# A change to a kernel

A Trainium2 kernel in raw Bass. Each change is traced through the code before it is run; then its result is given, and at the end why.

## The reference

~~~python
import numpy as np
import jax
import jax.numpy as jnp
def _softmax(x, axis=-1):
    return jax.nn.softmax(x, axis=axis)
def _gelu(x):
    return jax.nn.gelu(x, approximate=True)
def _silu(x):
    return jax.nn.silu(x)
def _sigmoid(x):
    return jax.nn.sigmoid(x)
def _layernorm(x, axis=-1, eps=1e-05):
    m = jnp.mean(x, axis=axis, keepdims=True)
    v = jnp.var(x, axis=axis, keepdims=True)
    return (x - m) / jnp.sqrt(v + eps)
def _scatter_add(tgt, idx, src, axis=0):
    return tgt.at[idx].add(src)
def _segment_sum(src, seg, n):
    return jax.ops.segment_sum(src, seg, n)
kernel_name = 'mk_adj_preln_d2_adj_r2_67c38e'
def setup_inputs(seed: int=0):
    np.random.seed(seed)
    _w = jnp.asarray
    def _rec_inputs():
        import jax
        import jax.numpy as jnp
        _gk = jax.random.key(seed)
        x = -0.006082 + 1.001 * jax.random.normal(jax.random.fold_in(_gk, 1), (8192, 64), jnp.float32)
        _w = (1.0 + jnp.arange(8192, dtype=jnp.float32)) ** (-0.5)
        _w = _w / _w.mean()
        _pij = jnp.clip(0.000244141 * _w[:, None] * _w[None, :], 0.0, 1.0)
        _a = jax.random.uniform(jax.random.fold_in(_gk, 2), (8192, 8192)) < _pij
        adj = _a.astype(jnp.int32)
        return (x, adj)
    x, adj = _rec_inputs()
    def _L0_gnn_setup():
        import jax, jax.numpy as jnp
        import numpy as np
        ALPHA = 0.2
        NEG_INF = -9000000000000000.0
        key = jax.random.key(seed)
        k1, k2, k3, k4 = jax.random.split(key, 4)
        N, F_IN, F_OUT = (512, 64, 64)
        h = jax.random.normal(k1, (N, F_IN), dtype=jnp.float32)
        adj = jax.random.randint(k2, (N, N), 0, 2, dtype=jnp.int32)
        lim_W = 1.414 * np.sqrt(6.0 / (F_IN + F_OUT))
        W = jax.random.uniform(k3, (F_IN, F_OUT), minval=-lim_W, maxval=lim_W, dtype=jnp.float32)
        lim_a = 1.414 * np.sqrt(6.0 / (2 * F_OUT + 1))
        a = jax.random.uniform(k4, (2 * F_OUT, 1), minval=-lim_a, maxval=lim_a, dtype=jnp.float32)
        return {'h': h, 'adj': adj, 'W': W, 'a': a}
    _L0_gnn_all = _L0_gnn_setup()
    _L0_gnn_in = {k: v for k, v in _L0_gnn_all.items() if k in ('W', 'a')}
    del _L0_gnn_all
    def _L1_gnn_setup():
        import jax, jax.numpy as jnp
        import numpy as np
        ALPHA = 0.2
        MASK_VAL = -9000000000000000.0
        key = jax.random.key(seed)
        k1, k2, k3 = jax.random.split(key, 3)
        N, D = (4096, 64)
        h = jax.random.normal(k1, (N, D), dtype=jnp.float32)
        adj = jax.random.randint(k2, (N, N), 0, 2, dtype=jnp.int32)
        a = jax.random.normal(k3, (2 * D, 1), dtype=jnp.float32) * (1.414 / np.sqrt(D))
        return {'h': h, 'adj': adj, 'a': a}
    _L1_gnn_all = _L1_gnn_setup()
    _L1_gnn_in = {k: v for k, v in _L1_gnn_all.items() if k in ('a',)}
    del _L1_gnn_all
    return {'x': x, 'adj': adj, 'L0_gnn_W': _L0_gnn_in['W'], 'L0_gnn_a': _L0_gnn_in['a'], 'L1_gnn_a': _L1_gnn_in['a']}
def reference(x, adj, L0_gnn_W, L0_gnn_a, L1_gnn_a):
    import jax
    import jax.numpy as jnp
    def _L0_gnn_ref(h, adj, W, a):
        import jax, jax.numpy as jnp
        import numpy as np
        ALPHA = 0.2
        NEG_INF = -9000000000000000.0
        F_OUT = W.shape[1]
        Wh = h @ W
        a1, a2 = (a[:F_OUT, 0], a[F_OUT:, 0])
        e = (Wh @ a1)[:, None] + (Wh @ a2)[None, :]
        e = jax.nn.leaky_relu(e, negative_slope=ALPHA)
        scores = jnp.where(adj > 0, e, jnp.float32(NEG_INF))
        attention = jax.nn.softmax(scores, axis=1)
        h_prime = attention @ Wh
        return jax.nn.elu(h_prime)
    def _L1_gnn_ref(h, adj, a):
        import jax, jax.numpy as jnp
        import numpy as np
        ALPHA = 0.2
        MASK_VAL = -9000000000000000.0
        D = h.shape[1]
        wh1 = h @ a[:D, :]
        wh2 = h @ a[D:, :]
        e = wh1 + wh2.T
        e = jnp.where(e > 0, e, ALPHA * e)
        scores = jnp.where(adj > 0, e, MASK_VAL)
        attention = jax.nn.softmax(scores, axis=1)
        h_prime = attention @ h
        return jax.nn.relu(h_prime)
    h = jnp.maximum(_layernorm(x, axis=-1), 0.0)
    x = x + _L0_gnn_ref(h, adj, L0_gnn_W, L0_gnn_a)
    h = jnp.maximum(_layernorm(x, axis=-1), 0.0)
    x = x + _L1_gnn_ref(h, adj, L1_gnn_a)
    return x
_drawn_inputs = setup_inputs
def setup_inputs(seed=0):
    import zlib
    import numpy as np
    out = dict(_drawn_inputs(seed))
    spreads = {}
    factors = {}
    for name, (base, spread) in spreads.items():
        noise = np.random.default_rng([zlib.crc32(name.encode()), seed]).standard_normal(out[name].shape)
        drawn = base * np.exp(spread * noise) if base else spread * noise
        out[name] = jnp.asarray(drawn.astype(out[name].dtype))
    for name, factor in factors.items():
        out[name] = (out[name] * factor).astype(out[name].dtype)
    return out
~~~

## The kernel

This version passes the check below. Parts that the changes do not touch are left out, as marked.

~~~python
import concourse.bass as bass
from concourse import mybir
from contextlib import ExitStack
F32 = mybir.dt.float32
F16 = mybir.dt.float16
I32 = mybir.dt.int32
U32 = mybir.dt.uint32
I16 = mybir.dt.int16
ALU = mybir.AluOpType
ACT = mybir.ActivationFunctionType
AX = mybir.AxisListType
P = 128
ALPHA = 0.2
EPS = 1e-5
MASKED = -9.0e15
FLOOR = -1.0e15
BITS = 16
EXPONENT = 0x7F800000
OFFSET = 1 << 24
USED = -3.0e38
SEG = 4
RING = 4
HEAD_UNITS = [
# ... lines 24 to 26 left out
TAIL_UNITS = [(2, 2)]
HEAD = len(HEAD_UNITS)
LEVELS0, LEVELS_HEAD, LEVELS_TAIL = 5, 4, 3
def units_of(t):
    return HEAD_UNITS[t] if t < HEAD else TAIL_UNITS
def levels_of(t):
    return LEVELS0 if t == 0 else LEVELS_HEAD if t < HEAD else LEVELS_TAIL
def chunks_of(t):
    return sum(c for _, c in units_of(t))
def groups_of(t):
    return -(-chunks_of(t) // 4)
def segments_of(t):
    out, at = [], 0
    for u, (_, c) in enumerate(units_of(t)):
        for k in range(0, c, SEG):
            out.append((u, at + k, k * P, min(SEG, c - k)))
        at += c
    return out
def word_rounds_of(t):
    return sum(r for r, _ in (units_of(t)[:-1] if t == 0 else units_of(t)))
def take_steps(t):
    rounds, units, levels = word_rounds_of(t), len(units_of(t)), levels_of(t)
    best = 2 * units_of(t)[-1][0] - 1
    return 2 * rounds + 5 + 3 * levels - 2 + 1 + best + 4 + units + (units > 1)
def score_steps(t):
    return len(segments_of(t)) + (len(segments_of(t)) > 1)
class Tile:
    def __init__(self, t, i=0):
        def so_far(of, tiles=None, per_turn=RING):
            return sum(of(k) for k in (range(t) if tiles is None else tiles)) + i * (per_turn * of(t))
        self.static, self.t = t, i * RING + t
        self.par, self.ring = t % 2, t % RING
        self.pair = i * (RING // 2) + t // 2
        self.units, self.chunks, self.groups = units_of(t), chunks_of(t), groups_of(t)
        self.segments, self.levels = segments_of(t), levels_of(t)
        self.slots = 8 * sum(r for r, _ in self.units)
        self.chunk = so_far(chunks_of)
        self.unit = so_far(lambda k: len(units_of(k)))
        self.segment = so_far(lambda k: len(segments_of(k)))
        self.group = so_far(groups_of)
        self.group_static = sum(groups_of(k) for k in range(t))
        self.ring_chunks = so_far(chunks_of, range(t % RING, t, RING), 1)
        self.take_step = so_far(take_steps)
        self.score_step = so_far(score_steps)
    def groups_until(self, back):
        return self.group - sum(groups_of(k) for k in range(self.static - back + 1, self.static))
class Window:
    def __init__(self, s, i, tiles):
        self.s, self.i, self.tiles = s, i, tiles
    def back(self, k):
        return Tile(self.s - k, self.i) if 0 <= self.s - k < self.tiles else None
def each_step(eng, tiles, lag, step, start=0):
    first = -(-(HEAD + lag) // RING) * RING
# ... lines 80 to 86 left out
def gat_kernel(nc, x_d, adj_d, w_d, a0_d, a1_d, out_d):
    N, D = x_d.shape
    NT = N // P
    WORDS = N // BITS
    HALF = N // 2
    TAIL = NT - HEAD
    NCH = sum(chunks_of(t) for t in range(NT))
    NU = sum(len(units_of(t)) for t in range(NT))
    C0 = chunks_of(0)
    CMAX = max(chunks_of(t) for t in range(1, NT))
    KMAX = max(8 * r for t in range(NT) for r, _ in units_of(t))
    EMAX = P * max(c for t in range(NT) for _, c in units_of(t))
    SLOTS = Tile(0).slots
    BELOW = max((levels_of(0) - 1) * 8 * word_rounds_of(0),
                max(levels_of(t) * 8 * word_rounds_of(t) for t in range(1, NT)))
    R = D + 2
    RG = D + 1
    SZ = NT * D
    PIECES = 4
    PT = NT // PIECES
    table_d = [nc.dram_tensor(f"table{n}", (N, RG), F32, kind="Internal").ap() for n in range(2)]
    s2_d = [nc.dram_tensor(f"s2_{n}", (N, 1), F32, kind="Internal").ap() for n in range(2)]
    x1_d = nc.dram_tensor("x1_scratch", (P, SZ), F32, kind="Internal").ap()
    ctx = ExitStack()
    with ctx:
        def sb(name, shape, dt=F32):
            return ctx.enter_context(nc.sbuf_tensor(name, shape, dt))
        def sem(name):
            return ctx.enter_context(nc.semaphore(name))
        def by_tile(ap, width=D):
            return ap.rearrange("p (t d) -> p t d", d=width)
        adj = [sb(f"adj{b}", [P, N], I32) for b in range(2)]
# ... lines 119 to 122 left out
        x3 = by_tile(x_all[:, :])
        agg = sb("agg", [P, SZ])
        agg3 = by_tile(agg[:, :])
        big_scores = agg[:, SZ - C0 * P:SZ]
        identity = sb("identity", [P, P])
        weights = sb("weights", [P, BITS * P], F16)
        before = sb("before", [P, P])
        mean_of = sb("mean_of", [P, P])
        word_no = sb("word_no", [P, WORDS])
        edge_no = sb("edge_no", [P, KMAX + EMAX], I16)
        select = sb("select", [SEG, SEG * P])
        room = sb("room", [P, NU])
        eps = sb("eps", [P, 1])
        keys = sb("keys", [P, WORDS])
# ... lines 137 to 154 left out
        count_all = sb("count_all", [P, NU])
        first_all = sb("first_all", [P, NU])
        middle = sb("middle", [P, NU])
        half_count = sb("half_count", [P, NU])
        reach = sb("reach", [P, NU])
# ... lines 160 to 180 left out
        pair_a, pair_b = sb("pair_a", [P, 2 * D]), sb("pair_b", [P, 2 * D])
        pair_s = sb("pair_s", [P, 4])
        root2 = sb("root2", [P, 2])
        stats = sb("stats", [P, 2 * 6])
        aggr = sb("aggr", [P, 4])
# ... lines 186 to 198 left out
        def ps(name, shape):
            return ctx.enter_context(nc.psum_tensor(name, shape, F32))
# ... lines 201 to 205 left out
        consts, dve_c = sem("consts_made"), sem("dve_const_step")
# ... lines 207 to 213 left out
        gates = sem("gate")
# ... lines 215 to 217 left out
        pool_1, pool_2, pool_3 = sem("pool_sum_step"), sem("pool_x_step"), sem("pool_h_step")
# ... lines 219 to 221 left out
        pool_m = sem("reach_made")
        class Table:
            def __init__(self, n):
                def s(name):
                    return sem(f"{name}_t{n}")
                self.n, self.layer = n, {0: 0, 2: 0, 3: 1}[n]
                self.step, self.act, self.var, self.root, self.h = (
                    s("dve_step"), s("act_step"), s("var_made"), s("root_made"), s("h_made"))
                self.wT_ps, self.wT, self.wa_ps, self.wa = s("wT_ps"), s("wT"), s("wa_ps"), s("wa")
                self.hT_ps, self.hT, self.rows_ps, self.rows = s("hT_ps"), s("hT"), s("rows_ps"), s("rows")
                self.mean_ps, self.mean, self.stored = s("mean_ps"), s("mean"), s("stored")
        class Attention:
            def __init__(self, n):
                def s(name):
                    self.signals.append(sem(f"{name}_{n}"))
                    return self.signals[-1]
                self.n, self.signals = n, []
                self.index_copied, self.rows_in = s("index_copied"), [s(f"rows_in{r}") for r in range(RING)]
                self.s2T_turned, self.s2T_made, self.s2_spread = s("s2T_turned"), s("s2T_made"), s("s2_spread")
                self.slope_made, self.distance_made, self.s2_read = (
                    s("slope_made"), s("distance_made"), s("s2_read"))
                self.masked, self.dve, self.shifted, self.probs = (
                    s("masked"), s("dve_score_step"), s("shifted"), s("probs_made"))
                self.turned, self.turned_copied, self.group_summed = (
                    s("turned"), s("turned_copied"), s("group_summed"))
                self.copied = s("sums_copied")
        class Dense:
            def __init__(self, n, spare=None):
                def s(name):
                    return spare.signals.pop() if spare else sem(f"dense_{name}_{n}")
                self.n = n
                self.s2, self.adj, self.dve, self.shifted, self.probs = (
                    s("s2"), s("adj_in"), s("dve_step"), s("shifted"), s("probs"))
                self.turned, self.copied, self.summed, self.done = s("turned"), s("copied"), s("summed"), s("done")
                self.post, self.neg, self.exp, self.x_in, self.x_out = s("post"), s("neg"), s("exp"), s("x_in"), s("x_out")
        first_table, dense_tables = Table(0), [Table(2), Table(3)]
        layers = [Attention(0), Attention(1)]
        dense_layers = [Dense(0, layers[1]), Dense(1)]
        block = ctx.enter_context(nc.Block())
        class Steps:
            def __init__(self, eng, s, base=0):
                self.eng, self.s, self.base, self.n = eng, s, base, 0
            def inc(self, ins):
                self.n += 1
                ins.then_inc(self.s, 1)
            def wait(self):
                self.eng.wait_ge(self.s, self.base + self.n)
            def __call__(self, ins):
                self.inc(ins)
                self.wait()
        def gate(eng):
            eng.sem_inc(gates, 1)
        def col(ap, at, n=1):
            return ap[:, bass.ds(at, n)]
        def tiles_of(ap3, t, n=1):
            return ap3[:, bass.ds(t, n), :]
        def head_of(ap):
            return ap[0:HEAD * P, :].rearrange("(t p) d -> p t d", p=P)
        def tail_of(ap):
            return ap[HEAD * P:N, :].rearrange("(p t) d -> p t d", p=P)
        adj_head = adj_d[0:HEAD * P, :].rearrange("(t p) n -> t p n", p=P)
        adj_tail = adj_d[HEAD * P:N, :].rearrange("(p t) n -> t p n", p=P)
        def rows_dma(eng, to_dram, ap_d, ap3, s):
            for part, view in ((slice(0, HEAD), head_of(ap_d)), (slice(HEAD, NT), tail_of(ap_d))):
                a, b = (view, ap3[:, part, :]) if to_dram else (ap3[:, part, :], view)
                eng.dma_start(a, b).then_inc(s, 16)
        def scores_of(tile):
            return big_scores if tile.static == 0 else scores[tile.par][:, 0:tile.chunks * P]
        def place_of_group(tile, k):
            return (range(4 * k, min(4 * k + 4, tile.chunks)), probsT[(tile.group_static + k) % 2])
        @block.sync
        def _(sp):
            def load_tile(w):
# ... lines 295 to 301 left out
                if done and w.s % 2 == 0:
                    sp.wait_ge(row_made, done.pair + 1)
                    src = table3[:, bass.ds(done.t, 2), 0:RG]
                    if done.static < HEAD:
# ... lines 306 to 330 left out
            def step(w):
                load_tile(w)
                if w.s == 2:
                    sp.wait_ge(first_table.rows, NT // 4)
                    rows_dma(sp, True, table_d[0], table3[:, :, 0:RG], first_table.stored)
# ... lines 336 to 368 left out
        def _(pool):
            G = nc.gpsimd
            def make_consts():
                G.memset(identity[:, :], 0.0).then_inc(consts, 1)
                G.memset(before[:, :], 1.0).then_inc(consts, 1)
                pool.wait_ge(consts, 2)
                G.affine_select(out=identity[:, :], in_=identity[:, :], compare_op=ALU.not_equal, fill=1.0,
                                base=0, pattern=[[-1, P]], channel_multiplier=1).then_inc(consts, 1)
                G.affine_select(out=before[:, :], in_=before[:, :], compare_op=ALU.is_gt, fill=0.0,
                                base=0, pattern=[[1, P]], channel_multiplier=-1).then_inc(consts, 1)
                G.iota(word_no[:, :], [[1, WORDS]], base=-OFFSET, channel_multiplier=0,
                       allow_small_or_imprecise_dtypes=True).then_inc(consts, 1)
                G.iota(edge_no[:, :], [[1, KMAX + EMAX]], base=-KMAX, channel_multiplier=0,
                       allow_small_or_imprecise_dtypes=True).then_inc(consts, 1)
                G.memset(h_sum[:, :], 0.0).then_inc(consts, 1)
            def gather(L, cur):
                if cur.static >= RING:
                    pool.wait_ge(L.group_summed, cur.groups_until(RING))
                G.tensor_copy(index[cur.ring][:, 0:cur.chunks], col(index_all, cur.chunk, cur.chunks)
                              ).then_inc(L.index_copied, 1)
                pool.wait_ge(L.index_copied, cur.t + 1)
                gate(pool)
                for c in range(cur.chunks):
                    G.indirect_dma_start(
                        rows[cur.ring][:, c * RG:(c + 1) * RG], None, table_d[L.n],
                        bass.IndirectOffsetOnAxis(ap=index[cur.ring][:, c:c + 1], axis=0)
                    ).then_inc(L.rows_in[cur.ring], 16)
            def reach_of(cur):
                n = len(cur.units)
                count = col(count_all, cur.unit, n)
                pool.wait_ge(firsts, cur.t + 1)
                G.tensor_scalar(col(half_count, cur.unit, n), count, -0.5, 0.5, ALU.mult, ALU.add
                                ).then_inc(pool_m, 1)
                G.tensor_scalar(col(reach, cur.unit, n), count, 0.5, -0.25, ALU.mult, ALU.add
                                ).then_inc(pool_m, 1)
                pool.wait_ge(pool_m, cur.t * 3 + 2)
                G.tensor_tensor(col(middle, cur.unit, n), col(half_count, cur.unit, n),
                                col(first_all, cur.unit, n), ALU.subtract).then_inc(pool_m, 1)
            def sums(a):
                c = Steps(pool, pool_1, a.pair * 3)
                wide = (P, 2, D)
                r = a.ring
                pool.wait_ge(recs, a.pair + 1)
                if a.static >= 2:
                    pool.wait_ge(pool_3, a.pair * 9)
                G.tensor_tensor(by_tile(pair_a[:, :]), acc3[:, r:r + 2, :],
                                rec[:, :].unsqueeze(2).to_broadcast(wide), ALU.mult).then_inc(pool_1, 1)
                G.tensor_tensor(by_tile(pair_b[:, :]), no_edge[:, :].unsqueeze(2).to_broadcast(wide),
                                mean_row[0][:, :].unsqueeze(1).to_broadcast(wide), ALU.mult
                                ).then_inc(pool_1, 1)
                c.n = 2
                c.wait()
                c(G.tensor_tensor(pair_a[:, :], pair_a[:, :], pair_b[:, :], ALU.add))
                G.tensor_scalar(pair_b[:, :], pair_a[:, :], 0.0, None, ALU.min).then_inc(neg_made, 1)
            def residual(a):
                c = Steps(pool, pool_2, a.pair * 3)
                pool.wait_ge(exp_made, a.pair + 1)
                c.inc(G.tensor_scalar(pair_b[:, :], pair_b[:, :], -1.0, None, ALU.add))
                c(G.tensor_scalar(pair_a[:, :], pair_a[:, :], 0.0, None, ALU.max))
                c(G.tensor_tensor(pair_a[:, :], pair_a[:, :], pair_b[:, :], ALU.add))
                G.tensor_tensor(tiles_of(x3, a.t, 2), by_tile(pair_a[:, :]), tiles_of(x3, a.t, 2), ALU.add
                                ).then_inc(x1_made, 1)
            def normal(a):
                c = Steps(pool, pool_3, a.pair * 9)
                v, z = pair_s[:, 0:2], pair_s[:, 2:4]
                var = aggr[:, :].rearrange("p (t v) -> p t v", v=2)[:, :, 1]
                pool.wait_ge(root_made, a.pair + 1)
                c.inc(G.tensor_scalar(v, var, EPS, None, ALU.add))
                c(G.tensor_tensor(z, root2[:, :], root2[:, :], ALU.mult))
                c(G.tensor_tensor(z, z, v, ALU.mult))
                c(G.tensor_scalar(z, z, -0.5, 1.5, ALU.mult, ALU.add))
                c(G.tensor_tensor(z, z, root2[:, :], ALU.mult))
                for k in range(2):
                    c.inc(G.tensor_scalar(pair_a[:, k * D:(k + 1) * D], x3[:, bass.ds(a.t + k, 1), :],
                                          aggr[:, 2 * k:2 * k + 1], z[:, k:k + 1], ALU.subtract, ALU.mult))
                c.wait()
                c(G.tensor_scalar(pair_a[:, :], pair_a[:, :], 0.0, None, ALU.max))
                G.tensor_copy(table3[:, bass.ds(a.t, 2), 0:D], by_tile(pair_a[:, :])).then_inc(h_made, 1)
                c(G.tensor_tensor(h_sum[:, :], h_sum[:, :], pair_a[:, :], ALU.add))
            def step(w):
                if w.back(1):
                    reach_of(w.back(1))
                cur = w.back(2)
                if cur:
                    pool.wait_ge(indexed, cur.t + 1)
                    gather(layers[0], cur)
                if w.s % 2 == 0 and w.back(8):
                    normal(w.back(8))
                if w.s % 2 == 0 and w.back(6):
                    sums(w.back(6))
                if w.s % 2 and w.back(7):
                    residual(w.back(7))
            def step2(w):
                if w.back(0):
                    gather(layers[1], w.back(0))
            make_consts()
            pool.wait_ge(first_table.stored, 32)
            each_step(pool, NT, 8, step)
            pool.wait_ge(flag_made, 1)
            dense = pool.value_load(flag[0:1, 0:1], min_val=0, max_val=1)
            with pool.If(dense < 1):
                pool.wait_ge(pair_out, NT // 2 * 16)
                each_step(pool, NT, RING, step2)
        @block.scalar
        def _(act):
            A = nc.scalar
            def roots(B, k, n):
                at = slice(k * (NT // n), (k + 1) * (NT // n))
                act.wait_ge(B.var, k + 1)
                A.activation(stat[:, NT:2 * NT][:, at], stat[:, 0:NT][:, at], ACT.Ln, bias=eps[:, :]
                             ).then_inc(B.act, 1)
# ... lines 480 to 482 left out
            def turn_weights(B):
                act.wait_ge(B.wT_ps, 1)
                A.copy(wT[:, :], sum_ps[0:D, 0:D]).then_inc(B.wT, 1)
                act.wait_ge(B.wa_ps, 1)
                A.copy(w_sb[:, D:R], sum_ps[0:D, 64:66]).then_inc(B.wa, 1)
            def make_table(B, quads):
                for q in quads:
                    act.wait_ge(B.hT_ps, q + 1)
                    if q >= 2:
                        act.wait_ge(B.rows_ps, q - 1)
                    A.copy(hT[q % 2][:, :], hT_ps[q % 2][0:D, :]).then_inc(B.hT, 1)
                    act.wait_ge(B.rows_ps, q + 1)
                    four = slice(4 * q, 4 * q + 4)
                    if B.layer == 0:
                        A.copy(table3[:, four, :], by_tile(rows_ps[q % 2][:, 0:4 * R], R)).then_inc(B.rows, 1)
                    else:
                        A.copy(table3[:, four, D:R], by_tile(rows_ps[q % 2][:, 0:8], 2)).then_inc(B.rows, 1)
            def mean(B):
                act.wait_ge(B.mean_ps, 1)
                A.copy(mean_row[B.layer][:, :], sum_ps[:, 0:D]).then_inc(B.mean, 1)
            def cast(cur, h):
                if h == 0:
                    act.wait_ge(adj_in[cur.par], cur.pair * 16 + 16)
                    if cur.static >= 2:
                        act.wait_ge(counted, cur.t - 1)
                if cur.static >= 1:
                    act.wait_ge(packs, cur.t * 2 - 1 + h)
                gate(act)
                A.activation(signs[h][:, :], adj[cur.par][:, h * HALF:(h + 1) * HALF], ACT.Sign,
                             accum_out=degree[cur.par][:, h:h + 1]).then_inc(casts, 1)
            def probs(L, t):
                act.wait_ge(L.shifted, t.t + 1)
                if t.static >= RING:
                    if L.n == 0:
                        act.wait_ge(recs, t.pair - 1)
                    else:
                        act.wait_ge(out_pairs, t.pair - 1)
                gate(act)
                sc = scores_of(t)
                A.activation(sc, sc, ACT.Exp, bias=shift[t.par][:, :],
                             accum_out=den[:, t.ring:t.ring + 1]).then_inc(L.probs, 1)
            def copy_s2(L, t, k):
                n = t.segments[k][3]
                act.wait_ge(L.s2T_turned, t.segment + (k + 1))
                A.copy(s2T[0:n, :], s2T_ps[0:n, 0:P]).then_inc(L.s2T_made, 1)
            def slopes(L, t, k):
                u, c0, e0, n = t.segments[k]
                g, w = t.segment + k, n * P
                if t.static or k:
                    act.wait_ge(L.masked, g)
                act.wait_ge(L.s2_spread, g + 1)
                gate(act)
                A.activation(slope[:, 0:w], s2_ps[:, 0:w], ACT.Identity, bias=col(s1_slope[L.n], t.t),
                             scale=ALPHA).then_inc(L.slope_made, 1)
                A.activation(mask[:, 0:w], edge_no[:, KMAX + e0:KMAX + e0 + w], ACT.Abs,
                             bias=col(middle, t.unit + u)).then_inc(L.distance_made, 1)
            def copy_turned(L, t):
                for k in range(t.groups):
                    chunks, buffer = place_of_group(t, k)
                    n = len(chunks) * P
                    act.wait_ge(L.turned, t.group + (k + 1))
                    if t.group_static + k >= 2:
                        act.wait_ge(L.group_summed, t.group + k - 1)
                    gate(act)
                    A.copy(buffer[:, 0:n], turned_ps[:, 0:n]).then_inc(L.turned_copied, 1)
            def step(w):
                L = layers[0]
                cur, t3, t4 = w.back(0), w.back(3), w.back(4)
                if t4:
                    probs(L, t4)
                if cur and w.s:
                    cast(cur, 0)
                if t3:
                    copy_s2(L, t3, 0)
                if cur and w.s:
                    cast(cur, 1)
                if t3:
                    act.wait_ge(pool_m, t3.t * 3 + 3)
                    gate(act)
                    slopes(L, t3, 0)
                    for k in range(1, len(t3.segments)):
                        copy_s2(L, t3, k)
                        slopes(L, t3, k)
                if t4:
                    copy_turned(L, t4)
                if w.s % 2 == 0 and w.back(6):
                    a = w.back(6)
                    act.wait_ge(neg_made, a.pair + 1)
                    A.activation(pair_b[:, :], pair_b[:, :], ACT.Exp).then_inc(exp_made, 1)
                if w.s % 2 and w.back(7):
                    a = w.back(7)
                    act.wait_ge(var_made, a.pair + 1)
                    if a.static >= 2:
                        act.wait_ge(pool_3, a.pair * 9)
                    gate(act)
                    A.activation(root2[:, :], aggr[:, :].rearrange("p (t v) -> p t v", v=2)[:, :, 1],
                                 ACT.Ln, bias=eps[:, :]).then_inc(act_r, 1)
                    act.wait_ge(act_r, a.pair + 1)
                    A.activation(root2[:, :], root2[:, :], ACT.Exp, scale=-0.5).then_inc(root_made, 1)
            def step2(w):
                L = layers[1]
                cur, t1 = w.back(0), w.back(1)
                if cur:
                    copy_s2(L, cur, 0)
                if t1:
                    probs(L, t1)
                if cur:
                    slopes(L, cur, 0)
                    for k in range(1, len(cur.segments)):
                        copy_s2(L, cur, k)
                        slopes(L, cur, k)
                if t1:
                    copy_turned(L, t1)
            def dense_attend(L):
                with act.Fori(0, NT) as i:
                    act.wait_ge(L.shifted, i + 1)
                    gate(act)
                    A.activation(dense_scores, dense_scores, ACT.Exp, bias=shift[0][:, :],
                                 accum_out=den[:, 0:1]).then_inc(L.probs, 1)
            act.preload_act_table_set("natural_log_exp_and_others")
            B = first_table
# ... lines 604 to 640 left out
        def _(dve):
            V = nc.vector
            def make_consts():
# ... lines 644 to 646 left out
                at = 0
                for t in range(HEAD):
                    for _, chunks in units_of(t):
                        c.inc(V.memset(room[:, at:at + 1], float(chunks * P)))
                        at += 1
                c.inc(V.memset(room[:, at:NU], float(TAIL_UNITS[0][1] * P)))
                dve.wait_ge(consts, 7)
                c.inc(V.tensor_copy(select[:, :].rearrange("k (c p) -> k c p", p=P),
                                    identity[0:SEG, 0:SEG].unsqueeze(2).to_broadcast((SEG, SEG, P))))
                for b in range(BITS):
                    c.inc(V.tensor_scalar(weights[:, b * P:(b + 1) * P], identity[:, :], float(1 << b),
                                          None, ALU.mult))
                c.wait()
                return c.n
            def normalise(B, k, n, src3, centred3, square3, out3):
# ... lines 662 to 670 left out
                c(V.tensor_reduce(var, square, AX.X, ALU.add))
                V.tensor_scalar(var, var, 1.0 / D, None, ALU.mult).then_inc(B.var, 1)
                dve.wait_ge(B.var, k + 1)
                c(V.tensor_scalar(mean, var, EPS, None, ALU.add))
                dve.wait_ge(B.root, k + 1)
# ... lines 676 to 777 left out
            def score(L, cur):
                c = Steps(dve, L.dve, cur.score_step)
                sc = scores_of(cur)
                for k, (u, c0, e0, n) in enumerate(cur.segments):
# ... lines 782 to 791 left out
                    dve.wait_ge(L.s2_read, g + 1)
                    c.wait()
                    gate(dve)
                    V.tensor_tensor_reduce(
# ... lines 796 to 803 left out
                if cur.static >= 2:
                    dve.wait_ge(L.probs, cur.t - 1)
                V.tensor_scalar(shift[cur.par][:, :], m, -1.0, None, ALU.mult).then_inc(L.shifted, 1)
                dve.wait_ge(L.shifted, cur.t + 1)
                assert c.n == score_steps(cur.static) - 0, (cur.static, c.n)
            def copy_sum(L, t):
                dve.wait_ge(L.group_summed, t.group + t.groups)
                if L.n == 0 and t.static >= RING:
                    dve.wait_ge(neg_made, t.pair - 1)
                V.tensor_copy(acc3[:, t.ring:t.ring + 1, :], sum_ps[:, 0:D].unsqueeze(1)
                              ).then_inc(L.copied, 1)
            def reciprocals(a, s, pairs_done):
                d = den[:, a.ring:a.ring + 2]
                c = Steps(dve, s, pairs_done * 2)
                c(V.tensor_scalar(no_edge[:, :], d, 0.5, None, ALU.is_lt))
                c(V.tensor_tensor(rec[:, :], d, no_edge[:, :], ALU.add))
            def variance(a):
                dve.wait_ge(x1_made, a.pair + 1)
                if a.static >= 2:
                    dve.wait_ge(pool_3, a.pair * 9)
                for k in range(2):
                    V.bn_stats(stats[:, 6 * k:6 * k + 6], x3[:, bass.ds(a.t + k, 1), :]).then_inc(dve_v, 1)
                dve.wait_ge(dve_v, a.pair * 3 + 2)
                V.bn_aggr(aggr[:, 0:2], stats[:, 0:6]).then_inc(dve_v, 1)
                V.bn_aggr(aggr[:, 2:4], stats[:, 6:12]).then_inc(var_made, 1)
                dve.wait_ge(var_made, a.pair + 1)
            def dot(a):
                dve.wait_ge(h_made, a.pair + 1)
                for k in range(2):
                    for j, out in enumerate((s1[1][:, bass.ds(a.t + k, 1)],
# ... lines 834 to 838 left out
                        if (k, j) == (1, 1):
                            ins.then_inc(row_made, 1)
                            dve.wait_ge(row_made, a.pair + 1)
                        else:
                            ins.then_inc(dve_d, 1)
                            dve.wait_ge(dve_d, a.pair * 3 + (2 * k + j + 1))
            def step(w):
                L = layers[0]
                if w.back(0):
                    take(w.back(0))
                if w.back(3):
                    score(L, w.back(3))
                if w.back(1):
                    index_of(w.back(1))
                if w.back(4):
                    copy_sum(L, w.back(4))
                if w.s % 2 and w.back(5):
                    a = w.back(5)
                    if a.static >= 2:
                        dve.wait_ge(neg_made, a.pair)
                    reciprocals(a, dve_r, a.pair)
                    V.reciprocal(rec[:, :], rec[:, :]).then_inc(recs, 1)
                if w.s % 2 and w.back(7):
                    variance(w.back(7))
                if w.s % 2 == 0 and w.back(8):
                    dot(w.back(8))
                if w.back(0):
                    place_of(w.back(0))
# ... lines 867 to 899 left out
            def step2(w):
                L = layers[1]
                if w.back(0):
                    score(L, w.back(0))
                if w.back(1):
                    copy_sum(L, w.back(1))
                if w.s % 2 == 0 and w.back(2):
                    dve.wait_ge(L.copied, w.back(2).t + 2)
                    finish(w.back(2))
            def dense_attend(L):
                BLK = SEG * P
# ... lines 911 to 984 left out
        def _(pe):
            T = nc.tensor
            def turn_weights(B):
                T.transpose(sum_ps[0:D, 0:D], w_sb[:, 0:D], identity[0:D, 0:D]).then_inc(B.wT_ps, 1)
                pe.wait_ge(B.wT, 1)
                T.matmul(sum_ps[0:D, 64:66], wT[:, :], a_sb[:, 0:2], start=True, stop=True
                         ).then_inc(B.wa_ps, 1)
                pe.wait_ge(B.wa, 1)
            def make_table(B, quads, pieces):
                rhs, n = (w_sb[:, :], R) if B.layer == 0 else (a_sb[:, 2:4], 2)
                for q in quads:
                    pe.wait_ge(B.h, q * pieces // (NT // 4) + 1)
                    if q >= 2:
                        pe.wait_ge(B.hT, q - 1)
                    for k in range(4):
                        t = 4 * q + k
                        h = agg3[:, t, :] if B.layer == 0 else table3[:, t, 0:D]
                        last = T.transpose(hT_ps[q % 2][0:D, k * P:(k + 1) * P], h, identity[:, :])
                    last.then_inc(B.hT_ps, 1)
                    pe.wait_ge(B.hT, q + 1)
                    if q >= 2:
                        pe.wait_ge(B.rows, q - 1)
                    for k in range(4):
                        last = T.matmul(rows_ps[q % 2][:, n * k:n * k + n], hT[q % 2][:, k * P:(k + 1) * P],
                                        rhs, start=True, stop=True)
                    last.then_inc(B.rows_ps, 1)
            def mean(B):
                pe.wait_ge(B.rows, NT // 4)
                for t in range(NT):
                    last = T.matmul(sum_ps[:, 0:D], mean_of[:, :], table3[:, t, 0:D], start=(t == 0),
                                    stop=(t == NT - 1))
                last.then_inc(B.mean_ps, 1)
            def words_of(cur, h):
                pe.wait_ge(casts, cur.t * 2 + (h + 1))
                if h == 0 and cur.static >= 2:
                    pe.wait_ge(counted, cur.t - 1)
                for b in range(BITS // 2):
                    bit = h * (BITS // 2) + b
                    last = T.matmul(packed[cur.par][:, :], weights[:, bit * P:(bit + 1) * P],
                                    signs[h][:, b * WORDS:(b + 1) * WORDS], start=(bit == 0),
                                    stop=(bit == BITS - 1))
                last.then_inc(packs, 1)
            def starts(t):
                pe.wait_ge(counted, t.t + 1)
                nu = len(t.units)
                T.matmul(starts_ps[:, 0:nu], before[:, :], col(count_all, t.unit, nu), start=True,
                         stop=True).then_inc(summed, 1)
            def pack_edges(t):
                slot, chunk = 0, 0
                for u, (r, chunks) in enumerate(t.units):
                    pe.wait_ge(placed, t.unit + (u + 1))
                    for c in range(chunks):
                        at = 2 * (chunk + c)
                        for k in range(8 * r):
                            src = 8 * r - k + c * P
                            last = T.matmul(edges_ps[:, at:at + 2], place[:, src:src + P],
                                            values[t.par][:, 2 * (slot + k):2 * (slot + k) + 2],
                                            start=(k == 0), stop=(k == 8 * r - 1))
                    last.then_inc(edged, 1)
                    slot += 8 * r
                    chunk += chunks
            def turn_s2(L, t, k):
                u, c0, e0, n = t.segments[k]
                if k == 0:
                    pe.wait_ge(L.rows_in[t.ring], (t.ring_chunks + t.chunks) * 16)
                if t.static or k:
                    pe.wait_ge(L.s2T_made, t.segment + k)
                s2 = by_tile(rows[t.ring][:, c0 * RG:(c0 + n) * RG], RG)[:, :, D]
                T.transpose(s2T_ps[0:n, 0:P], s2, identity[:, :]).then_inc(L.s2T_turned, 1)
            def spread_s2(L, t, k):
                n = t.segments[k][3]
                pe.wait_ge(L.s2T_made, t.segment + (k + 1))
                if t.static or k:
                    pe.wait_ge(L.s2_read, t.segment + k)
                for c in range(n):
                    last = T.matmul(s2_ps[:, c * P:(c + 1) * P], select[0:n, c * P:(c + 1) * P],
                                    s2T[0:n, :], start=True, stop=True)
                last.then_inc(L.s2_spread, 1)
            def turn_probs(L, t, k):
                if k == 0:
                    pe.wait_ge(L.probs, t.t + 1)
                if t.static or k:
                    pe.wait_ge(L.turned_copied, t.group + k)
                chunks, _ = place_of_group(t, k)
                sc = scores_of(t)
                for c in chunks:
                    last = T.transpose(turned_ps[:, (c % 4) * P:(c % 4 + 1) * P],
                                       sc[:, c * P:(c + 1) * P], identity[:, :])
                last.then_inc(L.turned, 1)
            def sum_rows(L, t):
                for k in range(t.groups):
                    if k:
                        turn_probs(L, t, k)
                    chunks, buffer = place_of_group(t, k)
                    pe.wait_ge(L.turned_copied, t.group + (k + 1))
                    if k == 0 and t.static:
                        pe.wait_ge(L.copied, t.t)
                    for c in chunks:
                        last = T.matmul(sum_ps[:, 0:D], buffer[:, (c % 4) * P:(c % 4 + 1) * P],
                                        rows[t.ring][:, c * RG:c * RG + D], start=(c == 0),
                                        stop=(c == t.chunks - 1))
                    last.then_inc(L.group_summed, 1)
            def step(w):
                L = layers[0]
                cur, t1, t3, t4 = (w.back(k) for k in (0, 1, 3, 4))
                if t3:
                    turn_s2(L, t3, 0)
                if cur and w.s:
                    words_of(cur, 0)
                if t1:
                    starts(t1)
                if t3:
                    spread_s2(L, t3, 0)
                if t4:
                    turn_probs(L, t4, 0)
                if cur and w.s:
                    words_of(cur, 1)
                if t3:
                    for k in range(1, len(t3.segments)):
                        turn_s2(L, t3, k)
                        spread_s2(L, t3, k)
                if t1:
                    pack_edges(t1)
                if t4:
                    sum_rows(L, t4)
            def step2(w):
                L = layers[1]
                cur, t1 = w.back(0), w.back(1)
                if cur:
                    turn_s2(L, cur, 0)
                    spread_s2(L, cur, 0)
                if t1:
                    turn_probs(L, t1, 0)
                if cur:
                    for k in range(1, len(cur.segments)):
                        turn_s2(L, cur, k)
                        spread_s2(L, cur, k)
                if t1:
                    sum_rows(L, t1)
            def chunk_of(sc, c):
                if c < HEAD:
                    return sc[:, c * P:(c + 1) * P]
                return sc[:, HEAD * P:N].rearrange("p (k t) -> p t k", t=TAIL)[:, c - HEAD, :]
            def dense_attend(L):
                with pe.Fori(0, NT) as i:
                    pe.wait_ge(L.probs, i + 1)
                    for q in range(NT // 4):
                        for k in range(4):
# ... lines 1133 to 1136 left out
                        for k in range(4):
                            c = 4 * q + k
                            last = T.matmul(sum_ps[:, 0:D], probsT[0][:, k * P:(k + 1) * P],
                                            table3[:, c, 0:D], start=(c == 0), stop=(c == NT - 1))
                    last.then_inc(L.summed, 1)
            B = first_table
            pe.wait_ge(consts, 7)
            pe.wait_ge(w_in, 6 * 16)
            turn_weights(B)
            make_table(B, range(0, NT // 8), PIECES)
            first = Window(0, 0, NT).back(0)
            pe.wait_ge(dve_c, 3 + sum(len(units_of(t)) for t in range(HEAD)) + 1 + BITS)
            words_of(first, 0)
            words_of(first, 1)
            make_table(B, range(NT // 8, NT // 4), PIECES)
            mean(B)
            pe.wait_ge(B.mean, 1)
            each_step(pe, NT, 8, step)
            pe.wait_ge(fault_made, 1)
# ... lines 1156 to 1159 left out
            with pe.If(dense < 1):
                pe.wait_ge(pool_3, NT // 2 * 9)
                for k in range(2):
                    last = T.matmul(sum_ps[:, 0:D], mean_of[:, :], h_sum[:, k * D:(k + 1) * D],
# ... lines 1164 to 1167 left out
            with pe.If(dense > 0):
                for L, B in zip(dense_layers, dense_tables):
# ... lines 1170 to 1173 left out
                    mean(B)
                    pe.wait_ge(B.mean, 1)
                    dense_attend(L)
_INS = ["x", "adj", "L0_gnn_W", "L0_gnn_a", "L1_gnn_a"]
def kernel(**inputs):
# ... lines 1179 to 1183 left out
    aps = [nc.dram_tensor(name, a.shape, mybir.dt.from_np(a.dtype), kind="ExternalInput").ap()
           for name, a in arrays.items()]
    out = nc.dram_tensor("out", arrays["in_x"].shape, F32, kind="ExternalOutput").ap()
# ... lines 1187 to 1189 left out
~~~

## The check

Each version is built for the chip and then run in the instruction-level simulator with its race detector on. The run must end, and the outputs must be finite and agree with the reference within bounds. A version can fail by a data race, a semaphore race, a deadlock, NaN or inf, wrong values, a read of memory that it has not written, or a refusal by the build. The simulator fills memory that was never written with NaN and refuses most reads of bytes that still belong to an earlier tile.

## Change 1, to the kernel above

~~~diff
--- before.py
+++ after.py
@@ -127,6 +127,7 @@
         identity = sb("identity", [P, P])
         weights = sb("weights", [P, BITS * P], F16)
         before = sb("before", [P, P])
+        halves, quarters = (sb(n, [P, len(HEAD_UNITS[0])]) for n in ("halves", "quarters"))
         mean_of = sb("mean_of", [P, P])
         word_no = sb("word_no", [P, WORDS])
         edge_no = sb("edge_no", [P, KMAX + EMAX], I16)
@@ -259,13 +260,15 @@
         dense_layers = [Dense(0, layers[1]), Dense(1)]
         block = ctx.enter_context(nc.Block())
         class Steps:
-            def __init__(self, eng, s, base=0):
-                self.eng, self.s, self.base, self.n = eng, s, base, 0
+            def __init__(self, eng, s, base=0, gated=False):
+                self.eng, self.s, self.base, self.n, self.gated = eng, s, base, 0, gated
             def inc(self, ins):
                 self.n += 1
                 ins.then_inc(self.s, 1)
             def wait(self):
                 self.eng.wait_ge(self.s, self.base + self.n)
+                if self.gated:
+                    gate(self.eng)
             def __call__(self, ins):
                 self.inc(ins)
                 self.wait()
@@ -381,6 +384,8 @@
                 G.iota(edge_no[:, :], [[1, KMAX + EMAX]], base=-KMAX, channel_multiplier=0,
                        allow_small_or_imprecise_dtypes=True).then_inc(consts, 1)
                 G.memset(h_sum[:, :], 0.0).then_inc(consts, 1)
+                G.memset(halves[:, :], 0.5).then_inc(consts, 1)
+                G.memset(quarters[:, :], 0.25).then_inc(consts, 1)
             def gather(L, cur):
                 if cur.static >= RING:
                     pool.wait_ge(L.group_summed, cur.groups_until(RING))
@@ -395,22 +400,24 @@
                     ).then_inc(L.rows_in[cur.ring], 16)
             def reach_of(cur):
                 n = len(cur.units)
-                count = col(count_all, cur.unit, n)
+                c = Steps(pool, pool_m, cur.t * 4, gated=True)
+                count, first, half, mid, far = (
+                    col(a, cur.unit, n) for a in (count_all, first_all, half_count, middle, reach))
                 pool.wait_ge(firsts, cur.t + 1)
-                G.tensor_scalar(col(half_count, cur.unit, n), count, -0.5, 0.5, ALU.mult, ALU.add
-                                ).then_inc(pool_m, 1)
-                G.tensor_scalar(col(reach, cur.unit, n), count, 0.5, -0.25, ALU.mult, ALU.add
-                                ).then_inc(pool_m, 1)
-                pool.wait_ge(pool_m, cur.t * 3 + 2)
-                G.tensor_tensor(col(middle, cur.unit, n), col(half_count, cur.unit, n),
-                                col(first_all, cur.unit, n), ALU.subtract).then_inc(pool_m, 1)
+                gate(pool)
+                c(G.tensor_tensor(half, count, halves[:, 0:n], ALU.mult))
+                c.inc(G.tensor_tensor(far, half, quarters[:, 0:n], ALU.subtract))
+                c(G.tensor_tensor(mid, half, first, ALU.subtract))
+                c.inc(G.tensor_tensor(mid, mid, halves[:, 0:n], ALU.add))
             def sums(a):
-                c = Steps(pool, pool_1, a.pair * 3)
+                c = Steps(pool, pool_1, a.pair * 3, gated=True)
                 wide = (P, 2, D)
                 r = a.ring
                 pool.wait_ge(recs, a.pair + 1)
+                gate(pool)
                 if a.static >= 2:
                     pool.wait_ge(pool_3, a.pair * 9)
+                    gate(pool)
                 G.tensor_tensor(by_tile(pair_a[:, :]), acc3[:, r:r + 2, :],
                                 rec[:, :].unsqueeze(2).to_broadcast(wide), ALU.mult).then_inc(pool_1, 1)
                 G.tensor_tensor(by_tile(pair_b[:, :]), no_edge[:, :].unsqueeze(2).to_broadcast(wide),
@@ -421,27 +428,29 @@
                 c(G.tensor_tensor(pair_a[:, :], pair_a[:, :], pair_b[:, :], ALU.add))
                 G.tensor_scalar(pair_b[:, :], pair_a[:, :], 0.0, None, ALU.min).then_inc(neg_made, 1)
             def residual(a):
-                c = Steps(pool, pool_2, a.pair * 3)
+                c = Steps(pool, pool_2, a.pair * 3, gated=True)
                 pool.wait_ge(exp_made, a.pair + 1)
+                gate(pool)
                 c.inc(G.tensor_scalar(pair_b[:, :], pair_b[:, :], -1.0, None, ALU.add))
                 c(G.tensor_scalar(pair_a[:, :], pair_a[:, :], 0.0, None, ALU.max))
                 c(G.tensor_tensor(pair_a[:, :], pair_a[:, :], pair_b[:, :], ALU.add))
                 G.tensor_tensor(tiles_of(x3, a.t, 2), by_tile(pair_a[:, :]), tiles_of(x3, a.t, 2), ALU.add
                                 ).then_inc(x1_made, 1)
             def normal(a):
-                c = Steps(pool, pool_3, a.pair * 9)
-                v, z = pair_s[:, 0:2], pair_s[:, 2:4]
-                var = aggr[:, :].rearrange("p (t v) -> p t v", v=2)[:, :, 1]
+                c = Steps(pool, pool_3, a.pair * 9, gated=True)
+                v, z, wide = pair_s[:, 0:2], pair_s[:, 2:4], (P, 2, D)
+                mean, var = (aggr[:, :].rearrange("p (t v) -> p t v", v=2)[:, :, k] for k in range(2))
                 pool.wait_ge(root_made, a.pair + 1)
+                gate(pool)
+                c.inc(G.tensor_tensor(by_tile(pair_a[:, :]), tiles_of(x3, a.t, 2),
+                                      mean.unsqueeze(2).to_broadcast(wide), ALU.subtract))
                 c.inc(G.tensor_scalar(v, var, EPS, None, ALU.add))
                 c(G.tensor_tensor(z, root2[:, :], root2[:, :], ALU.mult))
                 c(G.tensor_tensor(z, z, v, ALU.mult))
                 c(G.tensor_scalar(z, z, -0.5, 1.5, ALU.mult, ALU.add))
                 c(G.tensor_tensor(z, z, root2[:, :], ALU.mult))
-                for k in range(2):
-                    c.inc(G.tensor_scalar(pair_a[:, k * D:(k + 1) * D], x3[:, bass.ds(a.t + k, 1), :],
-                                          aggr[:, 2 * k:2 * k + 1], z[:, k:k + 1], ALU.subtract, ALU.mult))
-                c.wait()
+                c(G.tensor_tensor(by_tile(pair_a[:, :]), by_tile(pair_a[:, :]),
+                                  z.unsqueeze(2).to_broadcast(wide), ALU.mult))
                 c(G.tensor_scalar(pair_a[:, :], pair_a[:, :], 0.0, None, ALU.max))
                 G.tensor_copy(table3[:, bass.ds(a.t, 2), 0:D], by_tile(pair_a[:, :])).then_inc(h_made, 1)
                 c(G.tensor_tensor(h_sum[:, :], h_sum[:, :], pair_a[:, :], ALU.add))
@@ -557,7 +566,7 @@
                 if cur and w.s:
                     cast(cur, 1)
                 if t3:
-                    act.wait_ge(pool_m, t3.t * 3 + 3)
+                    act.wait_ge(pool_m, t3.t * 4 + 4)
                     gate(act)
                     slopes(L, t3, 0)
                     for k in range(1, len(t3.segments)):
@@ -650,7 +659,7 @@
                         c.inc(V.memset(room[:, at:at + 1], float(chunks * P)))
                         at += 1
                 c.inc(V.memset(room[:, at:NU], float(TAIL_UNITS[0][1] * P)))
-                dve.wait_ge(consts, 7)
+                dve.wait_ge(consts, 9)
                 c.inc(V.tensor_copy(select[:, :].rearrange("k (c p) -> k c p", p=P),
                                     identity[0:SEG, 0:SEG].unsqueeze(2).to_broadcast((SEG, SEG, P))))
                 for b in range(BITS):
@@ -824,6 +833,7 @@
                 for k in range(2):
                     V.bn_stats(stats[:, 6 * k:6 * k + 6], x3[:, bass.ds(a.t + k, 1), :]).then_inc(dve_v, 1)
                 dve.wait_ge(dve_v, a.pair * 3 + 2)
+                gate(dve)
                 V.bn_aggr(aggr[:, 0:2], stats[:, 0:6]).then_inc(dve_v, 1)
                 V.bn_aggr(aggr[:, 2:4], stats[:, 6:12]).then_inc(var_made, 1)
                 dve.wait_ge(var_made, a.pair + 1)
@@ -1140,7 +1150,7 @@
                                             table3[:, c, 0:D], start=(c == 0), stop=(c == NT - 1))
                     last.then_inc(L.summed, 1)
             B = first_table
-            pe.wait_ge(consts, 7)
+            pe.wait_ge(consts, 9)
             pe.wait_ge(w_in, 6 * 16)
             turn_weights(B)
             make_table(B, range(0, NT // 8), PIECES)
~~~

### Trace

1. The hunks in order.
 - New SBUF tensors `halves` and `quarters`, each `[P, len(HEAD_UNITS[0])]` fp32.
 - `Steps` gains `gated`; a gated `wait` also does `sem_inc(gates, 1)`.
 - Pool `make_consts` adds two memsets, so `consts` grows.
 - `reach_of` is rewritten with four `tensor_tensor` steps on `pool_m`; it touches `half_count`, `reach`, `middle`.
 - `sums` and `residual` use gated steps and extra gates.
 - `normal` does one wide subtract and one wide multiply on `pair_a` and `x3` instead of two `tensor_scalar`.
 - ACT waits on `pool_m` at `t3.t * 4 + 4`.
 - DVE and PE wait for `consts` 9.
 - `variance` gains a gate.

2. New tensors and constants. Per partition each takes 4 bytes per unit of tile 0, so the growth is small. Increments of `consts`: two memsets (2), two `affine_select` (4), two `iota` (6), `h_sum` (7), `halves` (8), `quarters` (9). Both changed waits ask for 9. Pool's own `pool.wait_ge(consts, 2)` comes before any of the later seven are issued, so only the first two can meet it. Other waits on `consts` in ACT's left-out lines cannot be judged.

3. Does Pool read `halves` before it lands? The Trainium skill says program order does not order the eight Q7 cores with each other, though core k serves its own 16 partitions and both instructions here work on the same partitions. There is also a chain: Pool waits `first_table.stored` at 32. The store waits `first_table.rows`, which needs PE's table matmuls, and PE starts after `pe.wait_ge(consts, 9)`. The bytes are therefore written before the first `reach_of`. The slice `halves[:, 0:n]` fits tile 0 exactly and the tail with n = 1; the other lists are partly left out.

4. Gates. `gate` only adds to `gates`. No printed line waits on it, and no data depends on it. Any reset or bound in `each_step` is left out.

5. `reach_of` counts. For cur.t = 0 the base is 0. `c(half)` raises `pool_m` to 1 and waits 1. `far` is the second increment; `c(mid)` is the third and waits 3. The final add is the fourth. At cur.t = 1 the base is 4 and the first wait is 5, which needs the preceding tile's fourth. The middle tile 30 starts at 120 and ends at 124; tile 63 ends at 256. ACT asks `t3.t * 4 + 4`, which is 4 for tile 0 and 124 for tile 30. Counts agree. `far` and `mid` read `half` after wait 1, and the last add reads `mid` after wait 3. Ordering is sound.

6. `reach_of` arithmetic. The tuple unpacks as count, first, half, mid, far against `count_all, first_all, half_count, middle, reach`, so the names match.
 - Before: `half_count = -0.5*count + 0.5`, `reach = 0.5*count - 0.25`, `middle = half_count - first`, that is `0.5 - count/2 - first`.
 - After: `half = 0.5*count`, `far = 0.5*count - 0.25`, `mid = half - first`, then `mid + 0.5`, that is `0.5 + count/2 - first`.

 `reach` is the same, `middle` is not: it is larger by exactly `count`.

7. Can an operand convention cancel that? Take count = 4, first = 10. Old middle is 0.5 - 2 - 10 = -11.5, and reach is 1.75. ACT computes `ACT.Abs` of `edge_no` plus `bias=col(middle, ...)`; edges 10, 11, 12, 13 give 1.5, 0.5, 0.5, 1.5, all below 1.75. New middle is 2 - 10 + 0.5 = -7.5, and edges 6, 7, 8, 9 are the ones within 1.75. Those slots belong to lower partitions' rows. A subtraction with swapped operands would give `first - half`, which is not the old value either. A negative `count_all` is excluded, as `reach` would then be negative in the passing code. The writers of `count_all` and `first_all` are in `take` and `place_of` lines the diff leaves alone, as is the ACT line in `slopes`. Nothing shown makes up the difference.

8. Does the error reach the output? `mask` decides which packed edges of a 128-row tile count for each row. The comparison inside `score` is left out, but its input distance is now centred `count` too low. Row 0 with first = 0 finds its window at negative numbers and selects no edge. Other rows attend over edges of earlier rows, giving different attention averages. The first layer's `x3` then feeds the second layer, which uses the same `middle` through `slopes(L, cur, 0)`. Whether a fault sends the run to the dense path is left to unseen lines in `judge`; nothing in the diff makes that path more likely.

9. NaN instead? An empty row has masked scores; the constants `MASKED` and `FLOOR` serve this case in left-out lines. `reciprocals` adds `no_edge` where den is below 0.5, so the denominator of an empty row becomes 1 and the mean row is used. Results stay finite.

10. `sums` and `residual`. The operations and their counts are unchanged, three per pair each; only gates are added. For a pair of 1 `sums` still waits `pool_3` at 9. Closed.

11. `normal` counts. The subtract is 1, `v` 2, z square 3 (wait 3), z·v 4, affine 5, z·root 6, wide multiply 7, relu 8, `h_sum` 9. The base step of 9 holds, and the waits at `a.pair * 9` and `NT // 2 * 9` still match. For pair 31 the last value is 288.

12. The wide subtract writes `pair_a` earlier than before. Is the last reader done? `residual` reads it in the instruction that raises `x1_made`; `variance` waits that, `var_made` leads to `root_made`, and `normal` waits `root_made` first. The multiply reads `pair_a` and `z` after wait 6, which includes the subtract. `mean` comes from `aggr`, columns 0 and 2, and the next `variance` waits `pool_3`. The value is (x - mean)·z, as before. All operands are SBUF, legal for GpSimd.

13. The gate in `variance` follows its wait and changes no order.

14. Weighing. The orderings, counts and new reads close in steps 2 to 5 and 10 to 13. The sign of the half count in `middle` is certain on every schedule: both layers' masks are shifted by `count` edges. The forecast is finite but wrong output.

Verdict before the run: it gives wrong values (chance of passing: 4 in 100).

### Result

The version gave wrong values.

~~~text
output 0 (8192, 64): relative error 6.371e-01 (under 2e-2 is asked for); farthest at (6619, 39): -0.410822331905365 for 5.625357627868652
~~~

## Trying a fix

Step 6 found it: `middle` came out larger by `count`, which fits relative error 6.371e-01 and -0.4108 for 5.6254 at (6619, 39). The repair must supply `0.5 - half - first` from the same four `tensor_tensor` steps, leaving `reach` and `pool_m` counts alone.

~~~diff
--- before.py
+++ after.py
@@ -408,6 +408,6 @@
                 c(G.tensor_tensor(half, count, halves[:, 0:n], ALU.mult))
                 c.inc(G.tensor_tensor(far, half, quarters[:, 0:n], ALU.subtract))
-                c(G.tensor_tensor(mid, half, first, ALU.subtract))
-                c.inc(G.tensor_tensor(mid, mid, halves[:, 0:n], ALU.add))
+                c(G.tensor_tensor(mid, half, first, ALU.add))
+                c.inc(G.tensor_tensor(mid, halves[:, 0:n], mid, ALU.subtract))
             def sums(a):
                 c = Steps(pool, pool_1, a.pair * 3, gated=True)
~~~

The add gives `half + first`, and the subtraction gives `0.5 - half - first`, the old `middle`; for count 4 and first 10 that is -11.5. Both instructions keep their place, waits and increments, so `pool_m` still rises by four per tile and no space is added. The remaining risk is a left-out reader of the old `half_count`, or a second fault that the wrong values hid; both look unlikely. Chance of passing: 93 in 100.

The patched version passed the check.

The pass confirms that the swapped add and subtract cure the fault in this program, with no order added and nothing of the change given up. It does not test the patch on a chip, where the patched version was not run. The other hunks passed only together, so none is proven alone. The first risk that the forecast names, a reader of the old `half_count`, was a guess at left-out lines. No further place to mend shows.

## Why change 1 failed

The rule comes from the code: `slopes` feeds `edge_no` plus `bias=col(middle, t.unit + u)` into `ACT.Abs`, so a distance is measured from minus `middle`, and both `count` and `first` must enter `middle` with a minus sign. Before the change `half_count` carried that sign itself, through the factor -0.5. A chip would compute the same wrong `middle` and be harmed too (not run).

The trace in hindsight. The forecast of finite but wrong values was right. Step 6 decided it by expanding both formulas, and step 7 confirmed it with -11.5 against -7.5. Recounted: 9 increments of `consts`; 4 of `pool_m` per tile, 256 after tile 63; 9 of `pool_3` per pair, 288 after pair 31. The finite result settles step 9's doubt about NaN, which rested on the left-out use of `MASKED` and `FLOOR`. Step 8 rested on the left-out comparison in `score` and on `judge`; step 4 left `each_step` open. The pass of the patched version bears out the counts and orderings of steps 2, 5, 10 and 11 in the simulator. The failing message names only an output element, so it does not isolate either layer.

To carry over. When fused multiply-add steps are split into plain tensor operations and a shared intermediate changes sign, expand every value derived from it symbolically and compare it with the old formula, with one numeric case. Here `reach` survived and `middle` did not.
